# A change to a kernel

A Trainium2 kernel in Tile for eight cores. Each change is traced through the code before it is run; then its result is given, and at the end why.

## The inputs

From the reference program:

~~~python
kernel_name = 'mk_perceiver_d1_seqx_r2_924c67'
~~~

The reference program's inputs, by name, type and shape, before any split over the cores:

~~~text
x: bfloat16 [16, 128, 512]
ctx_1024: bfloat16 [16, 2048, 512]
L0_xattn_wq: bfloat16 [512, 512]
L0_xattn_bq: bfloat16 [512]
L0_xattn_wk: bfloat16 [512, 512]
L0_xattn_bk: bfloat16 [512]
L0_xattn_wv: bfloat16 [512, 512]
L0_xattn_bv: bfloat16 [512]
L0_xattn_wo: bfloat16 [512, 512]
L0_xattn_bo: bfloat16 [512]
L0_attn_ln1_scale: bfloat16 [512]
L0_attn_ln1_bias: bfloat16 [512]
L0_attn_wq: bfloat16 [512, 16, 32]
L0_attn_wk: bfloat16 [512, 16, 32]
L0_attn_wv: bfloat16 [512, 16, 32]
L0_attn_wo: bfloat16 [16, 32, 512]
L0_attn_ln2_scale: bfloat16 [512]
L0_attn_ln2_bias: bfloat16 [512]
L0_attn_w1: bfloat16 [512, 2048]
L0_attn_b1: bfloat16 [2048]
L0_attn_w2: bfloat16 [2048, 512]
L0_attn_b2: bfloat16 [512]
L0_ffn_w_gate: bfloat16 [1408, 512]
L0_ffn_w_up: bfloat16 [1408, 512]
L0_ffn_w_down: bfloat16 [512, 1408]
~~~

## The kernel

This version passes the check below.

~~~python
import concourse.bass as bass
import concourse.tile as tile
from concourse import mybir
F32 = mybir.dt.float32
BF = mybir.dt.bfloat16
ALU = mybir.AluOpType
AF = mybir.ActivationFunctionType
AX = mybir.AxisListType
ET = mybir.EngineType
ALLC = ("core_a", "core_b", "hbm")
GROUPS = [list(range(8))]
NB = 2
S = 2048
SCALE = 1.0 / (32.0 ** 0.5)
C6 = (1.0 / 6.0) * (1.0 + 2.0 ** -22)
def input_shard_spec():
    return {
        "x": (ALLC, None, None),
        "ctx_1024": (ALLC, None, None),
        "L0_ffn_w_gate": (ALLC, None),
        "L0_ffn_w_up": (ALLC, None),
        "L0_ffn_w_down": (ALLC, None),
    }
def kernel(tc, ins, outs):
    nc = tc.nc
    out = outs[0]
    V, A, P, T, SY = nc.vector, nc.scalar, nc.gpsimd, nc.tensor, nc.sync
    from contextlib import ExitStack
    with ExitStack() as st:
        sb = st.enter_context(tc.sbuf_pool(name="sb", bufs=1))
        sb2 = st.enter_context(tc.sbuf_pool(name="sb2", bufs=2))
        sbc = st.enter_context(tc.sbuf_pool(name="sbc", bufs=8))
        ps_s = st.enter_context(tc.psum_pool(name="ps_s", bufs=1))
        ps_o = st.enter_context(tc.psum_pool(name="ps_o", bufs=2))
        ps_w = st.enter_context(tc.psum_pool(name="ps_w", bufs=2))
        att = ExitStack()
        sb3 = att.enter_context(tc.sbuf_pool(name="sb3", bufs=2))
        sb4 = att.enter_context(tc.sbuf_pool(name="sb4", bufs=1))
        tp = [None, None]
        ms = st.enter_context(tc.manual_schedule(engines={ET.PE, ET.Activation, ET.DVE, ET.Pool}))
        ident = sb.tile([128, 128], BF, name="ident")
        P.memset(ident[:], 1.0)
        P.affine_select(out=ident[:], in_=ident[:], compare_op=ALU.is_equal, fill=0.0, base=0,
                        pattern=[[-1, 128]], channel_multiplier=1)
        mhalf = sb.tile([128, 2], F32, name="mhalf")
        P.memset(mhalf[:], -0.5)
        nmask = sb.tile([128, 128], BF, name="nmask")
        P.memset(nmask[:], 0.0)
        P.affine_select(out=nmask[:], in_=nmask[:], compare_op=ALU.is_ge, fill=-1e30, base=0,
                        pattern=[[1, 128]], channel_multiplier=-1)
        VVt = [sb4.tile([128, 4, 16, 33], BF, name=f"VV{i}") for i in range(2)]
        for t in VVt:
            P.memset(t[:, :, :, 32:33], 1.0)
        xs = sb.tile([128, NB, 512], BF, name="xs")
        ctx_raw = []
        def load_ctx(n, split=1):
            src = ins["ctx_1024"][n // 4, :, :].rearrange("(p n) h -> p n h", n=16)
            t = sbc.tile([128, 4, 512], BF, name="ctxraw")
            w = 4 // split
            c = n % 4
            for i in range(split):
                SY.dma_start(out=t[:, i * w:(i + 1) * w, :], in_=src[:, c * 4 + i * w:c * 4 + (i + 1) * w, :])
            ctx_raw.append(t)
        def load_w(key, rr=None):
            t = sb.tile([128, 4, 512], BF, name=dict(L0_attn_wo="w_L0_xattn_wq").get(key, "w_" + key))
            ap = ins[key]
            flat = ap.rearrange(rr) if rr else ap
            SY.dma_start(out=t[:], in_=flat.rearrange("(k p) n -> p k n", p=128))
            return t
        A.dma_start(out=xs[:], in_=ins["x"][:, :, :].rearrange("b p h -> p b h"))
        load_ctx(0, 2)
        rows = sb.tile([44, 128], BF, name="rows")
        r0 = 0
        OFF = {}
        for key, nr in [("L0_xattn_bq", 4), ("L0_xattn_bk", 4), ("L0_xattn_bv", 4), ("L0_attn_ln1_scale", 4),
                        ("L0_attn_ln1_bias", 4), ("L0_attn_ln2_scale", 4), ("L0_attn_ln2_bias", 4), ("L0_attn_b1", 16)]:
            A.dma_start(out=rows[r0:r0 + nr, :], in_=ins[key][:].rearrange("(g p) -> g p", p=128))
            OFF[key] = r0
            r0 += nr
        wk = load_w("L0_xattn_wk")
        wq = load_w("L0_xattn_wq")
        wv = load_w("L0_xattn_wv")
        for n in range(1, 4):
            load_ctx(n)
        wsh = sb.tile([128, 4096], BF, name="gat")
        gsh = wsh[0:88, 0:1024].rearrange("p (j h) -> p j h", j=2)
        ush = wsh[0:88, 1024:2048].rearrange("p (j h) -> p j h", j=2)
        dsh = wsh[0:64, 2048:3456]
        SY.dma_start(out=gsh, in_=ins["L0_ffn_w_gate"][:, :].rearrange("(p j) h -> p j h", j=2))
        SY.dma_start(out=ush, in_=ins["L0_ffn_w_up"][:, :].rearrange("(p j) h -> p j h", j=2))
        SY.dma_start(out=dsh, in_=ins["L0_ffn_w_down"][:, :])
        load_ctx(4)
        load_ctx(5)
        wo = load_w("L0_xattn_wo")
        bo_b = sb.tile([128, 512], BF, name="bo_b")
        SY.dma_start(out=bo_b[:], in_=ins["L0_xattn_bo"][:].unsqueeze(0).broadcast_to([128, 512]))
        b2_b = sb.tile([128, 512], BF, name="b2_b")
        SY.dma_start(out=b2_b[:], in_=ins["L0_attn_b2"][:].unsqueeze(0).broadcast_to([128, 512]))
        aq = load_w("L0_attn_wq", "d h m -> d (h m)")
        ak = load_w("L0_attn_wk", "d h m -> d (h m)")
        av = load_w("L0_attn_wv", "d h m -> d (h m)")
        load_ctx(6)
        load_ctx(7)
        ao = load_w("L0_attn_wo", "h m d -> (h m) d")
        w1, w2 = [], []
        for c in range(4):
            t = sbc.tile([128, 4, 512], BF, name="ctxraw")
            SY.dma_start(out=t[:], in_=ins["L0_attn_w1"][:, c * 512:(c + 1) * 512].rearrange("(k p) n -> p k n", p=128))
            w1.append(t)
        for c in range(4):
            t = sbc.tile([128, 4, 512], BF, name="ctxraw")
            SY.dma_start(out=t[:], in_=ins["L0_attn_w2"][c * 512:(c + 1) * 512, :].rearrange("(k p) n -> p k n", p=128))
            w2.append(t)
        cols = sb.tile([128, 44], F32, name="cols")
        def col(key, i):
            o = OFF[key] + i
            return cols[:, o:o + 1]
        def ln_stats(src, tag):
            st6 = sb2.tile([128, 6], F32, name="st6")
            V.bn_stats(st6[:], src)
            mv = sb2.tile([128, 2], F32, name="mv")
            V.bn_aggr(mv[:], st6[:])
            return mv
        def rstd_of(mv, specs, tag):
            n = len(specs)
            ve = sb2.tile([128, n], F32, name="ve")
            for i, (m, a) in enumerate(specs):
                V.tensor_scalar(out=ve[:, i:i + 1], in0=mv[:, 1:2], scalar1=m, scalar2=a, op0=ALU.mult, op1=ALU.add)
            r = sb2.tile([128, n], F32, name="rstd")
            P.tensor_tensor(out=r[:], in0=ve[:], in1=mhalf[:, 0:n], op=ALU.pow)
            return r
        def quant_scale(src, npart, n):
            nb = n // 16
            s3 = src.rearrange("p (b k) -> p b k", k=16)
            am = sb2.tile([npart, nb], F32, name="q_am")
            V.tensor_reduce(out=am[:], in_=s3, axis=AX.X, op=ALU.max, apply_absolute_value=True)
            sc = sb2.tile([npart, nb], F32, name="q_sc")
            V.tensor_scalar(out=sc[:], in0=am[:], scalar1=C6, scalar2=1e-12, op0=ALU.mult, op1=ALU.max)
            inv = sb2.tile([npart, nb], F32, name="q_inv")
            V.reciprocal(inv[:], sc[:])
            bc = lambda t: t[:].unsqueeze(2).broadcast_to([npart, nb, 16])
            return s3, bc(sc), bc(inv)
        def quant(src, npart, n, dst, a, m):
            s3, sc, inv = quant_scale(src, npart, n)
            a3 = a.rearrange("p (b k) -> p b k", k=16)
            V.tensor_tensor(out=a3, in0=s3, in1=inv, op=ALU.mult)
            A.activation(out=m, in_=a, func=AF.Abs, scale=4194304.0)
            V.scalar_tensor_tensor(out=a, in0=m, scalar=6291456.0, in1=a, op0=ALU.max, op1=ALU.add)
            V.scalar_tensor_tensor(out=a, in0=m, scalar=6291456.0, in1=a, op0=ALU.max, op1=ALU.subtract)
            V.scalar_tensor_tensor(out=dst.rearrange("p (b k) -> p b k", k=16), in0=a3, scalar=-1.0,
                                   in1=sc, op0=ALU.mult, op1=ALU.mult)
        def quant_pool(src, npart, n, dst, a, m):
            s3, sc, inv = quant_scale(src, npart, n)
            a3 = a.rearrange("p (b k) -> p b k", k=16)
            P.tensor_tensor(out=a3, in0=s3, in1=inv, op=ALU.mult)
            A.activation(out=m, in_=a, func=AF.Abs, scale=4194304.0)
            P.tensor_scalar(out=m, in0=m, scalar1=6291456.0, scalar2=None, op0=ALU.max)
            P.tensor_tensor(out=a, in0=a, in1=m, op=ALU.add)
            P.tensor_tensor(out=a, in0=a, in1=m, op=ALU.subtract)
            P.tensor_tensor(out=dst.rearrange("p (b k) -> p b k", k=16), in0=a3, in1=sc, op=ALU.mult)
        QT, xnTs, xns = [None, None], [None, None], [None, None]
        def q_ln(b):
            mv = ln_stats(xs[:, b, :], "q")
            r = rstd_of(mv, [(1.0, 1e-5)], "q")
            xn = xns[b] = sb2.tile([128, 512], BF, name="xn")
            V.tensor_scalar(out=xn[:], in0=xs[:, b, :], scalar1=mv[:, 0:1], scalar2=r[:, 0:1], op0=ALU.subtract, op1=ALU.mult)
        def q_tr(b):
            p = ps_w.tile([128, 4, 128], BF, name="pw")
            for i in range(4):
                T.transpose(p[:, i, :], xns[b][:, i * 128:(i + 1) * 128], ident[:])
            xnTs[b] = sb2.tile([128, 4, 128], BF, name="xnT")
            V.tensor_copy(xnTs[b][:], p[:])
        def q_mm(b):
            pq = ps_w.tile([128, 4, 128], F32, name="pw")
            for g in range(4):
                for k in range(4):
                    T.matmul(pq[:, g, :], lhsT=wq[:, k, g * 128:(g + 1) * 128], rhs=xnTs[b][:, k, :], start=(k == 0), stop=(k == 3))
            QT[b] = sb.tile([128, 4, 128], BF, name=f"QT{b}")
            for g in range(4):
                V.tensor_scalar(out=QT[b][:, g, :], in0=pq[:, g, :], scalar1=col("L0_xattn_bq", g), scalar2=None, op0=ALU.add)
        KTs, VVs, cTs, Os = {}, {}, {}, [None, None]
        def pT(n, hp):
            def f():
                if hp == 0:
                    cTs[n] = sb3.tile([128, 4, 512], BF, name="ctxT")
                p = ps_w.tile([128, 2, 512], BF, name="pw")
                for hh in range(2):
                    for j in range(4):
                        T.transpose(p[:, hh, j * 128:(j + 1) * 128],
                                    ctx_raw[n][:, j, (hp * 2 + hh) * 128:(hp * 2 + hh + 1) * 128], ident[:])
                V.tensor_copy(cTs[n][:, hp * 2:hp * 2 + 2, :], p[:])
            return f
        def pK(n, g):
            def f():
                if g == 0:
                    KTs[n] = sb3.tile([128, 4, 512], BF, name="KT")
                p = ps_w.tile([128, 512], F32, name="pw")
                for k in range(4):
                    T.matmul(p[:], lhsT=wk[:, k, g * 128:(g + 1) * 128], rhs=cTs[n][:, k, :], start=(k == 0), stop=(k == 3))
                V.tensor_scalar(out=KTs[n][:, g, :], in0=p[:], scalar1=col("L0_xattn_bk", g), scalar2=None, op0=ALU.add)
            return f
        def pV(n, j):
            def f():
                VVs[n] = VVt[n % 2]
                p = ps_w.tile([128, 512], F32, name="pw")
                for k in range(4):
                    T.matmul(p[:], lhsT=cTs[n][:, k, j * 128:(j + 1) * 128], rhs=wv[:, k, :], start=(k == 0), stop=(k == 3))
                src = p[:].rearrange("p (h d) -> p h d", d=32)
                if j % 2 == 0:
                    V.tensor_copy(VVs[n][:, j, :, 0:32], src)
                else:
                    A.copy(VVs[n][:, j, :, 0:32], src)
            return f
        def pieces(n):
            t = [pT(n + 1, 0), pT(n + 1, 1)] if n < 7 else []
            k = [pK(n, g) for g in range(4)]
            v = [pV(n, j) for j in range(4)]
            return k + [v[0]] + t[:1] + v[1:3] + t[1:] + v[3:]
        def scores(n, j):
            b = n // 4
            sps = ps_s.tile([128, 4, 512], F32, name="S")
            for g in range(4):
                for r in range(4):
                    T.matmul(sps[:, r, g * 128:(g + 1) * 128], lhsT=KTs[n][32 * r:32 * r + 32, g, j * 128:j * 128 + 128],
                             rhs=QT[b][32 * r:32 * r + 32, g, :], start=True, stop=True)
            pr = sb3.tile([128, 4, 4, 128], BF, name="Pr")
            A.activation(out=pr[:].rearrange("p r g q -> p r (g q)"), in_=sps[:], func=AF.Exp, scale=SCALE)
            return pr
        def pv(n, j, pr):
            b, kt = n // 4, (n % 4) * 4 + j
            if kt == 0:
                Os[b] = [ps_o.tile([128, 512], F32, name="Ob") for _ in range(2)]
            O = Os[b]
            for r in range(4):
                for g in range(4):
                    h = 4 * g + r
                    slot = r * 4 + g
                    o = O[slot // 8][:, (slot % 8) * 33:(slot % 8) * 33 + 33]
                    T.matmul(o, lhsT=pr[:, r, g, :], rhs=VVs[n][:, j, h, :], start=(kt == 0 and slot % 8 == 0), stop=(kt == 15),
                             skip_group_check=True)
        def heads_out(O, dst):
            d5 = dst.rearrange("p (g r d) -> p r g d", g=4, r=4)
            for bk in range(2):
                o4 = O[bk][:, 0:264].rearrange("p (s d) -> p s d", d=33)
                rl = sb2.tile([128, 8], F32, name="rl")
                V.reciprocal(rl[:], o4[:, :, 32])
                for rr in range(2):
                    V.tensor_tensor(out=d5[:, bk * 2 + rr], in0=o4[:, rr * 4:rr * 4 + 4, 0:32],
                                    in1=rl[:, rr * 4:rr * 4 + 4].unsqueeze(2).broadcast_to([128, 4, 32]), op=ALU.mult)
        wmine = sb.tile([128, 2112], BF, name="wmine")
        wall = sb.tile([128, 8, 2112], BF, name="wall")
        def ffn_weights():
            qa = sb.tile([88, 1024], F32, name="qa_w")
            qm = sb.tile([88, 1024], F32, name="qm_w")
            jobs = [(wsh[0:88, 0:1024], 88, 1024), (wsh[0:88, 1024:2048], 88, 1024),
                    (wsh[0:64, 2048:2752], 64, 704), (wsh[0:64, 2752:3456], 64, 704)]
            for i, (qd, npt, n) in enumerate(jobs):
                yield
                s3, sc, inv = quant_scale(qd, npt, n)
                a, m = qa[0:npt, 0:n], qm[0:npt, 0:n]
                a3 = a.rearrange("p (b k) -> p b k", k=16)
                P.tensor_tensor(out=a3, in0=s3, in1=inv, op=ALU.mult)
                yield
                yield
                A.activation(out=m, in_=a, func=AF.Abs, scale=4194304.0)
                P.tensor_scalar(out=m, in0=m, scalar1=6291456.0, scalar2=None, op0=ALU.max)
                P.tensor_tensor(out=a, in0=a, in1=m, op=ALU.add)
                P.tensor_tensor(out=a, in0=a, in1=m, op=ALU.subtract)
                P.tensor_tensor(out=qd.rearrange("p (b k) -> p b k", k=16), in0=a3, in1=sc, op=ALU.mult)
            yield
            for i in range(2):
                qd = wsh[0:88, i * 1024:(i + 1) * 1024]
                dst = wmine[:, i * 704:(i + 1) * 704].rearrange("p (k c j) -> p j k c", k=4, j=2)
                for j in range(2):
                    p = ps_w.tile([128, 4, 88], BF, name="pw")
                    for k in range(4):
                        T.transpose(p[:, k, :], qd[:, j * 512 + k * 128:j * 512 + (k + 1) * 128], ident[0:88, 0:88])
                    V.tensor_copy(dst[:, j], p[:])
                    yield
            yield
            yield
            dst = wmine[:, 1408:2112].rearrange("p (i d) -> p i d", d=64)
            p = ps_w.tile([128, 11, 64], BF, name="pw")
            for i in range(11):
                T.transpose(p[:, i, :], dsh[:, i * 128:(i + 1) * 128], ident[0:64, 0:64])
            V.tensor_copy(dst, p[:])
            yield
            with tc.collective(replica_groups=GROUPS, shared_outs=[wall[:]], sems=1) as cc:
                (recv,) = cc.sems
                inc = cc.remote_dma_broadcast_einops(wall[:], wmine[:], remote_sem=recv, repeat="R p f -> S p R f")
                cc.wait_inc(recv, inc, acquire=[wall[:]])
        outs_sb = sb.tile([128, NB, 512], BF, name="outs_sb")
        sbt2 = [None, None]
        def tail(b):
            sbt = tp[b]
            cnt = [0]
            def wt(sh, dt=F32):
                cnt[0] += 1
                if b == 1 and cnt[0] % 2:
                    return ps_o.tile(sh, dt, name="Ob")
                return ps_w.tile(sh, dt, name="pw")
            def tr4(src, n=4):
                p = wt([128, n, 128], BF)
                for i in range(n):
                    T.transpose(p[:, i, :], src[:, i * 128:(i + 1) * 128], ident[:])
                return p
            def affine4(dst, p, s, o):
                for k in range(4):
                    if k % 2 == 0:
                        V.tensor_scalar(out=dst[:, k, :], in0=p[:, k, :], scalar1=col(s, k), scalar2=col(o, k), op0=ALU.mult, op1=ALU.add)
                    else:
                        A.activation(out=dst[:, k, :], in_=p[:, k, :], func=AF.Identity, scale=col(s, k), bias=col(o, k))
            ao_ = sbt.tile([128, 512], BF, name="ao_")
            heads_out(Os[b], ao_[:])
            xb = sbt.tile([128, 512], F32, name="xb")
            P.tensor_tensor(out=xb[:], in0=xs[:, b, :], in1=bo_b[:], op=ALU.add)
            yield
            p = tr4(ao_[:])
            aoT = sbt.tile([128, 4, 128], BF, name="aoT")
            for k in range(4):
                if k % 2 == 0:
                    V.tensor_scalar(out=aoT[:, k, :], in0=p[:, k, :], scalar1=col("L0_xattn_bv", k), scalar2=None, op0=ALU.add)
                else:
                    A.activation(out=aoT[:, k, :], in_=p[:, k, :], func=AF.Identity, bias=col("L0_xattn_bv", k))
            yield
            pw = wt([128, 512])
            for k in range(4):
                T.matmul(pw[:], lhsT=aoT[:, k, :], rhs=wo[:, k, :], start=(k == 0), stop=(k == 3))
            x1 = sbt.tile([128, 512], F32, name="x1")
            V.tensor_tensor(out=x1[:], in0=pw[:], in1=xb[:], op=ALU.add)
            mv = ln_stats(x1[:], "l1")
            r = rstd_of(mv, [(1.0, 1e-5), (1.0 + 1e-6, 1e-11)], "l1")
            z = sbt.tile([128, 512], BF, name="z")
            V.tensor_scalar(out=z[:], in0=x1[:], scalar1=mv[:, 0:1], scalar2=r[:, 1:2], op0=ALU.subtract, op1=ALU.mult)
            y0 = sbt.tile([128, 512], F32, name="y0")
            P.tensor_scalar(out=y0[:], in0=x1[:], scalar1=mv[:, 0:1], scalar2=r[:, 0:1], op0=ALU.subtract, op1=ALU.mult)
            base = sbt.tile([128, 512], F32, name="xb")
            P.tensor_tensor(out=base[:], in0=x1[:], in1=b2_b[:], op=ALU.add)
            yield
            p = tr4(z[:])
            zT = sbt.tile([128, 4, 128], BF, name="zT")
            affine4(zT, p, "L0_attn_ln1_scale", "L0_attn_ln1_bias")
            va = sbt.tile([128, 16, 33], BF, name="va")
            P.memset(va[:, :, 32:33], 1.0)
            yield
            qk = []
            for w, nm in ((aq, "fq"), (ak, "fk")):
                pq = wt([128, 4, 128])
                for g in range(4):
                    for k in range(4):
                        T.matmul(pq[:, g, :], lhsT=w[:, k, g * 128:(g + 1) * 128], rhs=zT[:, k, :], start=(k == 0), stop=(k == 3))
                f = sbt.tile([128, 4, 128], BF, name=nm)
                V.tensor_scalar(out=f[:], in0=pq[:], scalar1=0.0, scalar2=0.001, op0=ALU.max, op1=ALU.add)
                qk.append(f)
                yield
            fq, fk = qk
            pv_ = wt([128, 512])
            for k in range(4):
                T.matmul(pv_[:], lhsT=zT[:, k, :], rhs=av[:, k, :], start=(k == 0), stop=(k == 3))
            A.copy(va[:, :, 0:32], pv_[:].rearrange("p (h d) -> p h d", d=32))
            yield
            am = sbt.tile([128, 4, 4, 128], BF, name="am")
            if b == 1:
                sps = ps_s.tile([128, 4, 512], F32, name="S")
            for rr in range(4):
                bank = sps[:, rr, :] if b == 1 else wt([128, 512])[:]
                T.matmul(bank.rearrange("p (g q) -> p g q", g=4), lhsT=ident[:], rhs=nmask[:].unsqueeze(1).broadcast_to([128, 4, 128]),
                         start=True, stop=False, skip_group_check=True)
                for g in range(4):
                    T.matmul(bank[:, g * 128:(g + 1) * 128], lhsT=fk[32 * rr:32 * rr + 32, g, :],
                             rhs=fq[32 * rr:32 * rr + 32, g, :], start=False, stop=True, skip_group_check=True)
                dst = am[:, rr].rearrange("p g q -> p (g q)")
                if rr % 2 == 0:
                    V.tensor_scalar(out=dst, in0=bank, scalar1=0.0, scalar2=None, op0=ALU.max)
                else:
                    A.activation(out=dst, in_=bank, func=AF.Relu)
                if rr == 1:
                    yield
            yield
            O = [wt([128, 512]) for _ in range(2)]
            for rr in range(4):
                for g in range(4):
                    slot = rr * 4 + g
                    T.matmul(O[slot // 8][:, (slot % 8) * 33:(slot % 8) * 33 + 33], lhsT=am[:, rr, g, :], rhs=va[:, 4 * g + rr, :],
                             start=True, stop=True, skip_group_check=True)
            at = sbt.tile([128, 512], BF, name="ao_")
            heads_out(O, at[:])
            yield
            p = tr4(at[:])
            atT = sbt.tile([128, 4, 128], BF, name="aoT")
            V.tensor_copy(atT[:, 0:2], p[:, 0:2])
            A.copy(atT[:, 2:4], p[:, 2:4])
            yield
            pw = wt([128, 512])
            for k in range(4):
                T.matmul(pw[:], lhsT=atT[:, k, :], rhs=ao[:, k, :], start=(k == 0), stop=(k == 3))
            xa = sbt.tile([128, 512], F32, name="xa")
            V.tensor_tensor(out=xa[:], in0=pw[:], in1=y0[:], op=ALU.add)
            mv = ln_stats(xa[:], "l2")
            r = rstd_of(mv, [(1.0, 1e-6)], "l2")
            y = sbt.tile([128, 512], BF, name="z")
            V.tensor_scalar(out=y[:], in0=xa[:], scalar1=mv[:, 0:1], scalar2=r[:, 0:1], op0=ALU.subtract, op1=ALU.mult)
            P.tensor_tensor(out=base[:], in0=base[:], in1=xa[:], op=ALU.add)
            yield
            p = tr4(y[:])
            yT = sbt.tile([128, 4, 128], BF, name="zT")
            affine4(yT, p, "L0_attn_ln2_scale", "L0_attn_ln2_bias")
            yield
            u = sbt.tile([128, 16, 128], BF, name="u")
            o1 = OFF["L0_attn_b1"]
            for mq in range(4):
                pm = wt([128, 4, 128])
                for mi in range(4):
                    for k in range(4):
                        T.matmul(pm[:, mi, :], lhsT=w1[mq][:, k, mi * 128:(mi + 1) * 128], rhs=yT[:, k, :], start=(k == 0), stop=(k == 3))
                V.tensor_tensor(out=u[:, mq * 4:mq * 4 + 4, :], in0=pm[:],
                                in1=cols[:, o1 + mq * 4:o1 + mq * 4 + 4].unsqueeze(2).broadcast_to([128, 4, 128]), op=ALU.add)
                if b == 1:
                    A.activation(out=u[:, mq * 4:mq * 4 + 4, :], in_=u[:, mq * 4:mq * 4 + 4, :], func=AF.Gelu_apprx_tanh)
                yield
            if b == 0:
                A.activation(out=u[:], in_=u[:], func=AF.Gelu_apprx_tanh)
                yield
            pw = wt([128, 512])
            for m in range(16):
                T.matmul(pw[:], lhsT=u[:, m, :], rhs=w2[m // 4][:, m % 4, :], start=(m == 0), stop=(m == 15))
            x2 = sbt.tile([128, 512], F32, name="x1")
            V.tensor_tensor(out=x2[:], in0=pw[:], in1=base[:], op=ALU.add)
            mv = ln_stats(x2[:], "l3")
            r = rstd_of(mv, [(1.0, 1e-5)], "l3")
            x3 = sbt.tile([128, 512], F32, name="xb")
            V.tensor_scalar(out=x3[:], in0=x2[:], scalar1=mv[:, 0:1], scalar2=r[:, 0:1], op0=ALU.subtract, op1=ALU.mult)
            xq = sbt.tile([128, 512], BF, name="z")
            qa = sbt.tile([128, 512], F32, name="xa")
            quant(x3[:], 128, 512, xq[:], qa[:], x3[:])
            yield
            p = tr4(xq[:])
            xqT = sbt.tile([128, 4, 128], BF, name="zT")
            V.tensor_copy(xqT[:, 0:2], p[:, 0:2])
            A.copy(xqT[:, 2:4], p[:, 2:4])
            yield
            hq = sbt.tile([128, 1408], BF, name="hq")
            hqT = sbt.tile([128, 11, 128], BF, name="hqT")
            hs = {}
            ptile = ps_s.tile([128, 4, 512], F32, name="S") if b == 1 else None
            def gu_mm(rp):
                pg = ptile[:, rp, 0:352] if b == 1 else wt([128, 352])[:]
                pu = wt([128, 352])
                for k in range(4):
                    T.matmul(pg.rearrange("p (a c) -> p a c", a=2), lhsT=xqT[:, k, :], rhs=wall[:, 2 * rp:2 * rp + 2, k * 176:(k + 1) * 176], start=(k == 0), stop=(k == 3))
                for k in range(4):
                    T.matmul(pu[:].rearrange("p (a c) -> p a c", a=2), lhsT=xqT[:, k, :], rhs=wall[:, 2 * rp:2 * rp + 2, 704 + k * 176:704 + (k + 1) * 176], start=(k == 0), stop=(k == 3))
                return pg, pu
            def gu_a(rp, pg, pu):
                th = sbt2[b].tile([128, 352], F32, name="th")
                A.activation(out=th[:], in_=pg, func=AF.Tanh, scale=0.5)
                h = sbt2[b].tile([128, 352], F32, name="h")
                V.scalar_tensor_tensor(out=h[:], in0=th[:], scalar=1.0, in1=pg, op0=ALU.add, op1=ALU.mult)
                V.scalar_tensor_tensor(out=h[:], in0=h[:], scalar=0.5, in1=pu[:], op0=ALU.mult, op1=ALU.mult)
                s3, sc, inv = quant_scale(h[:], 128, 352)
                a = th[:]
                P.tensor_tensor(out=a.rearrange("p (b k) -> p b k", k=16), in0=s3, in1=inv, op=ALU.mult)
                A.activation(out=h[:], in_=a, func=AF.Abs, scale=4194304.0)
                hs[rp] = (a, h[:], sc)
            def gu_b(rp):
                a, m, sc = hs[rp]
                V.scalar_tensor_tensor(out=a, in0=m, scalar=6291456.0, in1=a, op0=ALU.max, op1=ALU.add)
                V.scalar_tensor_tensor(out=a, in0=m, scalar=6291456.0, in1=a, op0=ALU.max, op1=ALU.subtract)
                V.scalar_tensor_tensor(out=hq[:, rp * 352:(rp + 1) * 352].rearrange("p (b k) -> p b k", k=16),
                                       in0=a.rearrange("p (b k) -> p b k", k=16), scalar=-1.0, in1=sc, op0=ALU.mult, op1=ALU.mult)
            def gu_t(rp):
                done, new = rp * 352 // 128, (rp + 1) * 352 // 128
                p = tr4(hq[:, done * 128:new * 128], new - done)
                if b == 0:
                    V.tensor_copy(hqT[:, done:new, :], p[:])
                else:
                    A.copy(hqT[:, done:new, :], p[:])
            if b == 0:
                for rp in range(6):
                    gu = gu_mm(rp) if rp < 4 else None
                    if 1 <= rp <= 4:
                        gu_b(rp - 1)
                    if rp < 4:
                        gu_a(rp, *gu)
                    if rp >= 2:
                        gu_t(rp - 2)
                    yield
            else:
                gus = [gu_mm(rp) for rp in range(4)]
                for rp in range(6):
                    if rp < 4:
                        gu_a(rp, *gus[rp])
                    if 1 <= rp <= 4:
                        gu_b(rp - 1)
                    if rp >= 2:
                        gu_t(rp - 2)
            pw = wt([128, 512])
            for i in range(11):
                T.matmul(pw[:], lhsT=hqT[:, i, :], rhs=wall[:, :, 1408 + i * 64:1408 + (i + 1) * 64], start=(i == 0), stop=(i == 10))
            V.tensor_tensor(out=outs_sb[:, b, :], in0=pw[:], in1=x2[:], op=ALU.add)
            yield
        def gather_out(b):
            gat = sb.tile([128, 8, 512], BF, name="gat")
            with tc.collective(replica_groups=GROUPS, shared_outs=[gat[:]], sems=1) as cc:
                (recv,) = cc.sems
                inc = cc.remote_dma_broadcast_einops(gat[:], outs_sb[:, b, :], remote_sem=recv, repeat="R p f -> S p R f")
                cc.wait_inc(recv, inc, acquire=[gat[:]])
            SY.dma_start(out=out[:, :, :].rearrange("(r b) p h -> b p r h", b=NB)[b], in_=gat[:])
        q_ln(0)
        pt = ps_w.tile([128, 44], BF, name="pw")
        T.transpose(pt[:], rows[:], ident[0:44, 0:44])
        V.tensor_copy(cols[:], pt[:])
        pT(0, 0)()
        pT(0, 1)()
        q_tr(0)
        for g in range(4):
            pK(0, g)()
        q_mm(0)
        q_ln(1)
        fw = ffn_weights()
        tA = None
        for n in range(8):
            if n == 0:
                todo = [[pV(0, j) for j in range(4)] + [pT(1, 0), pT(1, 1)]]
                nx = pieces(1)
                todo += [nx[0:3], nx[3:6], nx[6:]]
            elif n < 7:
                nx = pieces(n + 1)
                todo = [nx[0:2], nx[2:4], nx[4:7], nx[7:]]
            else:
                todo = [[], [], [], []]
            if n == 1:
                todo[0].append(lambda: q_tr(1))
                todo[1].append(lambda: q_mm(1))
            for j in range(4):
                pr = scores(n, j)
                if tA is not None:
                    next(tA, None)
                for f in todo[j]:
                    f()
                if n < 4:
                    next(fw, None)
                pv(n, j, pr)
                if tA is not None:
                    next(tA, None)
            if n == 3:
                for _ in fw:
                    pass
                tp[0] = st.enter_context(tc.sbuf_pool(name="tpA", bufs=1, side="right"))
                sbt2[0] = st.enter_context(tc.sbuf_pool(name="tpA2", bufs=1, side="right"))
                tA = tail(0)
                next(tA)
        for _ in tA:
            pass
        att.close()
        tp[1] = st.enter_context(tc.sbuf_pool(name="tpB", bufs=1, reuse_waits="tile"))
        sbt2[1] = st.enter_context(tc.sbuf_pool(name="tpB2", bufs=2, reuse_waits="tile"))
        tB = tail(1)
        gather_out(0)
        for _ in tB:
            pass
        gather_out(1)
~~~

## The check

Each version is built for the chip and then run in the instruction-level simulator with its race detector on. The run must end, and the outputs must be finite and agree with the reference within bounds. A version can fail by a data race, a semaphore race, a deadlock, NaN or inf, wrong values, a read of memory that it has not written, or a refusal by the build. The simulator fills memory that was never written with NaN and refuses most reads of bytes that still belong to an earlier tile. Tile gives a tile its slot at its first write; tiles of one tag take their slots in the order in which the code first writes them, while other ready work may be reordered; a deadlock over slots is found when the kernel is built. The race detector takes semaphore waits and drains, with what follows from them, as order. Queue order serves between TensorE's matmuls and transposes, except in the row-tile case below; on another engine it does not order a compute instruction's write after an earlier compute instruction's read, whatever the distance. It also counts as data races, when nothing orders them, two engines on one PSUM bank and 32-partition quadrant, reads included; two matmuls from different row tiles of one tiling mode into one bank and quadrant; and two Pool instructions in which different Q7 cores both read or both write the same 16 partitions, the cores being counted from each operand's start partition. A wait on an engine's compute instruction covers its earlier compute instructions. Most reads of SBUF or PSUM bytes last written under another tensor's name are refused, padding included.

## Change 1, to the kernel above

~~~diff
--- before.py
+++ after.py
@@ -30,10 +30,10 @@
         sb = st.enter_context(tc.sbuf_pool(name="sb", bufs=1))
         sb2 = st.enter_context(tc.sbuf_pool(name="sb2", bufs=2))
         sbc = st.enter_context(tc.sbuf_pool(name="sbc", bufs=8))
-        ps_s = st.enter_context(tc.psum_pool(name="ps_s", bufs=1))
         ps_o = st.enter_context(tc.psum_pool(name="ps_o", bufs=2))
         ps_w = st.enter_context(tc.psum_pool(name="ps_w", bufs=2))
         att = ExitStack()
+        ps_s = att.enter_context(tc.psum_pool(name="ps_s", bufs=1))
         sb3 = att.enter_context(tc.sbuf_pool(name="sb3", bufs=2))
         sb4 = att.enter_context(tc.sbuf_pool(name="sb4", bufs=1))
         tp = [None, None]
@@ -140,24 +140,10 @@
             V.reciprocal(inv[:], sc[:])
             bc = lambda t: t[:].unsqueeze(2).broadcast_to([npart, nb, 16])
             return s3, bc(sc), bc(inv)
-        def quant(src, npart, n, dst, a, m):
-            s3, sc, inv = quant_scale(src, npart, n)
-            a3 = a.rearrange("p (b k) -> p b k", k=16)
-            V.tensor_tensor(out=a3, in0=s3, in1=inv, op=ALU.mult)
-            A.activation(out=m, in_=a, func=AF.Abs, scale=4194304.0)
-            V.scalar_tensor_tensor(out=a, in0=m, scalar=6291456.0, in1=a, op0=ALU.max, op1=ALU.add)
-            V.scalar_tensor_tensor(out=a, in0=m, scalar=6291456.0, in1=a, op0=ALU.max, op1=ALU.subtract)
-            V.scalar_tensor_tensor(out=dst.rearrange("p (b k) -> p b k", k=16), in0=a3, scalar=-1.0,
-                                   in1=sc, op0=ALU.mult, op1=ALU.mult)
-        def quant_pool(src, npart, n, dst, a, m):
-            s3, sc, inv = quant_scale(src, npart, n)
-            a3 = a.rearrange("p (b k) -> p b k", k=16)
-            P.tensor_tensor(out=a3, in0=s3, in1=inv, op=ALU.mult)
-            A.activation(out=m, in_=a, func=AF.Abs, scale=4194304.0)
-            P.tensor_scalar(out=m, in0=m, scalar1=6291456.0, scalar2=None, op0=ALU.max)
-            P.tensor_tensor(out=a, in0=a, in1=m, op=ALU.add)
-            P.tensor_tensor(out=a, in0=a, in1=m, op=ALU.subtract)
-            P.tensor_tensor(out=dst.rearrange("p (b k) -> p b k", k=16), in0=a3, in1=sc, op=ALU.mult)
+        def quant_fin(a, m, sc, dst, E):
+            for _ in range(2):
+                V.scalar_tensor_tensor(out=a, in0=m, scalar=6291456.0, in1=a, op0=ALU.max, op1=ALU.subtract)
+            E.tensor_tensor(out=dst.rearrange("p (b k) -> p b k", k=16), in0=a.rearrange("p (b k) -> p b k", k=16), in1=sc, op=ALU.mult)
         QT, xnTs, xns = [None, None], [None, None], [None, None]
         def q_ln(b):
             mv = ln_stats(xs[:, b, :], "q")
@@ -211,11 +197,6 @@
                 else:
                     A.copy(VVs[n][:, j, :, 0:32], src)
             return f
-        def pieces(n):
-            t = [pT(n + 1, 0), pT(n + 1, 1)] if n < 7 else []
-            k = [pK(n, g) for g in range(4)]
-            v = [pV(n, j) for j in range(4)]
-            return k + [v[0]] + t[:1] + v[1:3] + t[1:] + v[3:]
         def scores(n, j):
             b = n // 4
             sps = ps_s.tile([128, 4, 512], F32, name="S")
@@ -291,14 +272,25 @@
                 cc.wait_inc(recv, inc, acquire=[wall[:]])
         outs_sb = sb.tile([128, NB, 512], BF, name="outs_sb")
         sbt2 = [None, None]
+        ps_t = [None]
         def tail(b):
             sbt = tp[b]
             cnt = [0]
             def wt(sh, dt=F32):
                 cnt[0] += 1
-                if b == 1 and cnt[0] % 2:
+                if b == 0:
+                    return ps_w.tile(sh, dt, name="pw")
+                i = cnt[0] % 4
+                if i == 1:
                     return ps_o.tile(sh, dt, name="Ob")
-                return ps_w.tile(sh, dt, name="pw")
+                if i == 3:
+                    return ps_w.tile(sh, dt, name="pw")
+                return ps_t[0].tile(sh, dt, name="pt")
+            def warm(n):
+                if b == 1:
+                    p = wt([128, 512])
+                    for _ in range(n):
+                        T.matmul(p[:], lhsT=ident[:], rhs=wo[:, 0, :], start=True, stop=True)
             def tr4(src, n=4):
                 p = wt([128, n, 128], BF)
                 for i in range(n):
@@ -306,19 +298,24 @@
                 return p
             def affine4(dst, p, s, o):
                 for k in range(4):
-                    if k % 2 == 0:
+                    if k < 2:
                         V.tensor_scalar(out=dst[:, k, :], in0=p[:, k, :], scalar1=col(s, k), scalar2=col(o, k), op0=ALU.mult, op1=ALU.add)
                     else:
                         A.activation(out=dst[:, k, :], in_=p[:, k, :], func=AF.Identity, scale=col(s, k), bias=col(o, k))
+            def halves(dst, p):
+                V.tensor_copy(dst[:, 0:2], p[:, 0:2])
+                A.copy(dst[:, 2:4], p[:, 2:4])
+            xb = sbt.tile([128, 512], F32, name="xb")
+            P.tensor_tensor(out=xb[:], in0=xs[:, b, :], in1=bo_b[:], op=ALU.add)
+            va = sbt.tile([128, 16, 33], BF, name="va")
+            P.memset(va[:, :, 32:33], 1.0)
             ao_ = sbt.tile([128, 512], BF, name="ao_")
             heads_out(Os[b], ao_[:])
-            xb = sbt.tile([128, 512], F32, name="xb")
-            P.tensor_tensor(out=xb[:], in0=xs[:, b, :], in1=bo_b[:], op=ALU.add)
             yield
             p = tr4(ao_[:])
             aoT = sbt.tile([128, 4, 128], BF, name="aoT")
             for k in range(4):
-                if k % 2 == 0:
+                if k < 2:
                     V.tensor_scalar(out=aoT[:, k, :], in0=p[:, k, :], scalar1=col("L0_xattn_bv", k), scalar2=None, op0=ALU.add)
                 else:
                     A.activation(out=aoT[:, k, :], in_=p[:, k, :], func=AF.Identity, bias=col("L0_xattn_bv", k))
@@ -326,10 +323,12 @@
             pw = wt([128, 512])
             for k in range(4):
                 T.matmul(pw[:], lhsT=aoT[:, k, :], rhs=wo[:, k, :], start=(k == 0), stop=(k == 3))
+            warm(7)
             x1 = sbt.tile([128, 512], F32, name="x1")
             V.tensor_tensor(out=x1[:], in0=pw[:], in1=xb[:], op=ALU.add)
             mv = ln_stats(x1[:], "l1")
             r = rstd_of(mv, [(1.0, 1e-5), (1.0 + 1e-6, 1e-11)], "l1")
+            yield
             z = sbt.tile([128, 512], BF, name="z")
             V.tensor_scalar(out=z[:], in0=x1[:], scalar1=mv[:, 0:1], scalar2=r[:, 1:2], op0=ALU.subtract, op1=ALU.mult)
             y0 = sbt.tile([128, 512], F32, name="y0")
@@ -340,8 +339,6 @@
             p = tr4(z[:])
             zT = sbt.tile([128, 4, 128], BF, name="zT")
             affine4(zT, p, "L0_attn_ln1_scale", "L0_attn_ln1_bias")
-            va = sbt.tile([128, 16, 33], BF, name="va")
-            P.memset(va[:, :, 32:33], 1.0)
             yield
             qk = []
             for w, nm in ((aq, "fq"), (ak, "fk")):
@@ -360,23 +357,19 @@
             A.copy(va[:, :, 0:32], pv_[:].rearrange("p (h d) -> p h d", d=32))
             yield
             am = sbt.tile([128, 4, 4, 128], BF, name="am")
-            if b == 1:
-                sps = ps_s.tile([128, 4, 512], F32, name="S")
             for rr in range(4):
-                bank = sps[:, rr, :] if b == 1 else wt([128, 512])[:]
-                T.matmul(bank.rearrange("p (g q) -> p g q", g=4), lhsT=ident[:], rhs=nmask[:].unsqueeze(1).broadcast_to([128, 4, 128]),
+                bank = wt([128, 512])
+                T.matmul(bank[:].rearrange("p (g q) -> p g q", g=4), lhsT=ident[:], rhs=nmask[:].unsqueeze(1).broadcast_to([128, 4, 128]),
                          start=True, stop=False, skip_group_check=True)
                 for g in range(4):
                     T.matmul(bank[:, g * 128:(g + 1) * 128], lhsT=fk[32 * rr:32 * rr + 32, g, :],
                              rhs=fq[32 * rr:32 * rr + 32, g, :], start=False, stop=True, skip_group_check=True)
                 dst = am[:, rr].rearrange("p g q -> p (g q)")
                 if rr % 2 == 0:
-                    V.tensor_scalar(out=dst, in0=bank, scalar1=0.0, scalar2=None, op0=ALU.max)
+                    V.tensor_scalar(out=dst, in0=bank[:], scalar1=0.0, scalar2=None, op0=ALU.max)
                 else:
-                    A.activation(out=dst, in_=bank, func=AF.Relu)
-                if rr == 1:
-                    yield
-            yield
+                    A.activation(out=dst, in_=bank[:], func=AF.Relu)
+                yield
             O = [wt([128, 512]) for _ in range(2)]
             for rr in range(4):
                 for g in range(4):
@@ -388,19 +381,20 @@
             yield
             p = tr4(at[:])
             atT = sbt.tile([128, 4, 128], BF, name="aoT")
-            V.tensor_copy(atT[:, 0:2], p[:, 0:2])
-            A.copy(atT[:, 2:4], p[:, 2:4])
+            halves(atT, p)
             yield
             pw = wt([128, 512])
             for k in range(4):
                 T.matmul(pw[:], lhsT=atT[:, k, :], rhs=ao[:, k, :], start=(k == 0), stop=(k == 3))
+            warm(7)
             xa = sbt.tile([128, 512], F32, name="xa")
             V.tensor_tensor(out=xa[:], in0=pw[:], in1=y0[:], op=ALU.add)
             mv = ln_stats(xa[:], "l2")
             r = rstd_of(mv, [(1.0, 1e-6)], "l2")
+            P.tensor_tensor(out=base[:], in0=base[:], in1=xa[:], op=ALU.add)
+            yield
             y = sbt.tile([128, 512], BF, name="z")
             V.tensor_scalar(out=y[:], in0=xa[:], scalar1=mv[:, 0:1], scalar2=r[:, 0:1], op0=ALU.subtract, op1=ALU.mult)
-            P.tensor_tensor(out=base[:], in0=base[:], in1=xa[:], op=ALU.add)
             yield
             p = tr4(y[:])
             yT = sbt.tile([128, 4, 128], BF, name="zT")
@@ -424,39 +418,52 @@
             pw = wt([128, 512])
             for m in range(16):
                 T.matmul(pw[:], lhsT=u[:, m, :], rhs=w2[m // 4][:, m % 4, :], start=(m == 0), stop=(m == 15))
+                if m == 7:
+                    yield
+            if b == 1:
+                dm = sb2.tile([128, 1], F32, name="dm")
+                A.activation(out=dm[:], in_=cols[:, 0:1], func=AF.Silu)
+            warm(20)
             x2 = sbt.tile([128, 512], F32, name="x1")
             V.tensor_tensor(out=x2[:], in0=pw[:], in1=base[:], op=ALU.add)
             mv = ln_stats(x2[:], "l3")
             r = rstd_of(mv, [(1.0, 1e-5)], "l3")
+            yield
             x3 = sbt.tile([128, 512], F32, name="xb")
             V.tensor_scalar(out=x3[:], in0=x2[:], scalar1=mv[:, 0:1], scalar2=r[:, 0:1], op0=ALU.subtract, op1=ALU.mult)
             xq = sbt.tile([128, 512], BF, name="z")
             qa = sbt.tile([128, 512], F32, name="xa")
-            quant(x3[:], 128, 512, xq[:], qa[:], x3[:])
+            s3, sc, inv = quant_scale(x3[:], 128, 512)
+            yield
+            V.tensor_tensor(out=qa[:].rearrange("p (b k) -> p b k", k=16), in0=s3, in1=inv, op=ALU.mult)
+            A.activation(out=x3[:], in_=qa[:], func=AF.Abs, scale=4194304.0)
+            yield
+            quant_fin(qa[:], x3[:], sc, xq[:], V)
             yield
             p = tr4(xq[:])
             xqT = sbt.tile([128, 4, 128], BF, name="zT")
-            V.tensor_copy(xqT[:, 0:2], p[:, 0:2])
-            A.copy(xqT[:, 2:4], p[:, 2:4])
+            halves(xqT, p)
             yield
             hq = sbt.tile([128, 1408], BF, name="hq")
             hqT = sbt.tile([128, 11, 128], BF, name="hqT")
             hs = {}
-            ptile = ps_s.tile([128, 4, 512], F32, name="S") if b == 1 else None
             def gu_mm(rp):
-                pg = ptile[:, rp, 0:352] if b == 1 else wt([128, 352])[:]
-                pu = wt([128, 352])
-                for k in range(4):
-                    T.matmul(pg.rearrange("p (a c) -> p a c", a=2), lhsT=xqT[:, k, :], rhs=wall[:, 2 * rp:2 * rp + 2, k * 176:(k + 1) * 176], start=(k == 0), stop=(k == 3))
-                for k in range(4):
-                    T.matmul(pu[:].rearrange("p (a c) -> p a c", a=2), lhsT=xqT[:, k, :], rhs=wall[:, 2 * rp:2 * rp + 2, 704 + k * 176:704 + (k + 1) * 176], start=(k == 0), stop=(k == 3))
+                pg, pu = wt([128, 352]), wt([128, 352])
+                for p, o in ((pg, 0), (pu, 704)):
+                    for k in range(4):
+                        T.matmul(p[:].rearrange("p (a c) -> p a c", a=2), lhsT=xqT[:, k, :],
+                                 rhs=wall[:, 2 * rp:2 * rp + 2, o + k * 176:o + (k + 1) * 176], start=(k == 0), stop=(k == 3))
                 return pg, pu
             def gu_a(rp, pg, pu):
                 th = sbt2[b].tile([128, 352], F32, name="th")
-                A.activation(out=th[:], in_=pg, func=AF.Tanh, scale=0.5)
                 h = sbt2[b].tile([128, 352], F32, name="h")
-                V.scalar_tensor_tensor(out=h[:], in0=th[:], scalar=1.0, in1=pg, op0=ALU.add, op1=ALU.mult)
-                V.scalar_tensor_tensor(out=h[:], in0=h[:], scalar=0.5, in1=pu[:], op0=ALU.mult, op1=ALU.mult)
+                if b == 0:
+                    A.activation(out=th[:], in_=pg[:], func=AF.Tanh, scale=0.5)
+                    V.scalar_tensor_tensor(out=h[:], in0=th[:], scalar=1.0, in1=pg[:], op0=ALU.add, op1=ALU.mult)
+                    V.scalar_tensor_tensor(out=h[:], in0=h[:], scalar=0.5, in1=pu[:], op0=ALU.mult, op1=ALU.mult)
+                else:
+                    A.activation(out=th[:], in_=pg[:], func=AF.Silu)
+                    V.tensor_tensor(out=h[:], in0=th[:], in1=pu[:], op=ALU.mult)
                 s3, sc, inv = quant_scale(h[:], 128, 352)
                 a = th[:]
                 P.tensor_tensor(out=a.rearrange("p (b k) -> p b k", k=16), in0=s3, in1=inv, op=ALU.mult)
@@ -464,17 +471,14 @@
                 hs[rp] = (a, h[:], sc)
             def gu_b(rp):
                 a, m, sc = hs[rp]
-                V.scalar_tensor_tensor(out=a, in0=m, scalar=6291456.0, in1=a, op0=ALU.max, op1=ALU.add)
-                V.scalar_tensor_tensor(out=a, in0=m, scalar=6291456.0, in1=a, op0=ALU.max, op1=ALU.subtract)
-                V.scalar_tensor_tensor(out=hq[:, rp * 352:(rp + 1) * 352].rearrange("p (b k) -> p b k", k=16),
-                                       in0=a.rearrange("p (b k) -> p b k", k=16), scalar=-1.0, in1=sc, op0=ALU.mult, op1=ALU.mult)
+                quant_fin(a, m, sc, hq[:, rp * 352:(rp + 1) * 352], P if b == 1 and rp < 3 else V)
             def gu_t(rp):
                 done, new = rp * 352 // 128, (rp + 1) * 352 // 128
                 p = tr4(hq[:, done * 128:new * 128], new - done)
-                if b == 0:
-                    V.tensor_copy(hqT[:, done:new, :], p[:])
-                else:
-                    A.copy(hqT[:, done:new, :], p[:])
+                A.copy(hqT[:, done:new, :], p[:])
+            def down(rp, pw):
+                for i in range(rp * 352 // 128, (rp + 1) * 352 // 128):
+                    T.matmul(pw[:], lhsT=hqT[:, i, :], rhs=wall[:, :, 1408 + i * 64:1408 + (i + 1) * 64], start=(i == 0), stop=(i == 10))
             if b == 0:
                 for rp in range(6):
                     gu = gu_mm(rp) if rp < 4 else None
@@ -482,9 +486,15 @@
                         gu_b(rp - 1)
                     if rp < 4:
                         gu_a(rp, *gu)
+                    yield
                     if rp >= 2:
                         gu_t(rp - 2)
                     yield
+                pw = wt([128, 512])
+                for rp in range(4):
+                    down(rp, pw)
+                    if rp == 1:
+                        yield
             else:
                 gus = [gu_mm(rp) for rp in range(4)]
                 for rp in range(6):
@@ -494,9 +504,11 @@
                         gu_b(rp - 1)
                     if rp >= 2:
                         gu_t(rp - 2)
-            pw = wt([128, 512])
-            for i in range(11):
-                T.matmul(pw[:], lhsT=hqT[:, i, :], rhs=wall[:, :, 1408 + i * 64:1408 + (i + 1) * 64], start=(i == 0), stop=(i == 10))
+                    if rp == 2:
+                        pw = wt([128, 512])
+                    if rp >= 3:
+                        down(rp - 3, pw)
+                down(3, pw)
             V.tensor_tensor(out=outs_sb[:, b, :], in0=pw[:], in1=x2[:], op=ALU.add)
             yield
         def gather_out(b):
@@ -519,30 +531,30 @@
         q_ln(1)
         fw = ffn_weights()
         tA = None
+        def ta(p):
+            if tA is not None and (n >= 6 or p % 2 == 1):
+                next(tA, None)
         for n in range(8):
-            if n == 0:
-                todo = [[pV(0, j) for j in range(4)] + [pT(1, 0), pT(1, 1)]]
-                nx = pieces(1)
-                todo += [nx[0:3], nx[3:6], nx[6:]]
-            elif n < 7:
-                nx = pieces(n + 1)
-                todo = [nx[0:2], nx[2:4], nx[4:7], nx[7:]]
-            else:
-                todo = [[], [], [], []]
-            if n == 1:
-                todo[0].append(lambda: q_tr(1))
-                todo[1].append(lambda: q_mm(1))
+            nk = [[], [0], [1], [2, 3]] if n < 7 else [[], [], [], []]
             for j in range(4):
                 pr = scores(n, j)
-                if tA is not None:
-                    next(tA, None)
-                for f in todo[j]:
-                    f()
+                ta(0)
+                pV(n, j)()
                 if n < 4:
                     next(fw, None)
+                ta(1)
+                if j == 0 and n < 7:
+                    pT(n + 1, 0)()
+                    pT(n + 1, 1)()
+                for g in nk[j]:
+                    pK(n + 1, g)()
+                if n == 2 and j == 0:
+                    q_tr(1)
+                if n == 2 and j == 1:
+                    q_mm(1)
+                ta(2)
                 pv(n, j, pr)
-                if tA is not None:
-                    next(tA, None)
+                ta(3)
             if n == 3:
                 for _ in fw:
                     pass
@@ -550,11 +562,12 @@
                 sbt2[0] = st.enter_context(tc.sbuf_pool(name="tpA2", bufs=1, side="right"))
                 tA = tail(0)
                 next(tA)
-        for _ in tA:
-            pass
+        left = sum(1 for _ in tA)
+        print("tail A steps left", left)
         att.close()
         tp[1] = st.enter_context(tc.sbuf_pool(name="tpB", bufs=1, reuse_waits="tile"))
         sbt2[1] = st.enter_context(tc.sbuf_pool(name="tpB2", bufs=2, reuse_waits="tile"))
+        ps_t[0] = st.enter_context(tc.psum_pool(name="ps_t", bufs=4, reuse_waits="tile"))
         tB = tail(1)
         gather_out(0)
         for _ in tB:
~~~

### Trace

1. The diff, in order.
 - `ps_s` (tag `S`, 4 banks) moves from `st` into `att`.
 - `quant` and `quant_pool` go; `quant_fin` comes. `pieces` goes.
 - The tail's `wt` gets a four-way rotation for b=1 over `ps_o`, `ps_w` and a new `ps_t` (tag `pt`, 4 banks). `warm` adds dummy matmuls.
 - `affine4` and `aoT` split k as 0,1 / 2,3. `xb` and `va` are written earlier. More yields appear.
 - The `am` banks come from `wt`, and `S` is gone from the tail.
 - `dm` and Silu appear for b=1. `gu_b` may finish on Pool. `down` is cut into parts.
 - The main loop issues `pV(n, j)` in its own j, prepares n+1 from j=0, and moves `q_tr(1)` and `q_mm(1)` to n=2. `ta` paces tail A.

2. PSUM space. During attention: `ps_o` 2 + `ps_w` 2 + `ps_s` 4 = 8 banks. `att.close()` drops 4 before `ps_t` takes 4, so 8 again; the Trainium skill gives 8 banks per partition. `ps_s` is the topmost PSUM pool when it closes. The first write of each `pt` bank must follow the last exp read of `S`; `reuse_waits="tile"` keeps that wait, in the form `tpB` uses. New SBUF is `dm`, 4 bytes padded to 32, times 2 slots.

3. `quant_fin` arithmetic. With M = max(m, 6291456), pass one gives fl(M − a) and pass two gives M − fl(M − a), which is a rounded to M's grid with its own sign. The old pair gave the negative and multiplied by −1; the new one multiplies by `sc` directly. For a = 0.7, M = 1.5·2^22 has spacing 0.5: M − 0.7 rounds to M − 0.5, and the second pass gives 0.5. For a = 5, M = 5·2^22 has spacing 2; M − 5 is a tie between M − 4 and M − 6, and both old and new round to an even mantissa, 4. Only values within a hair of a power of two differ by sign. Values agree.

4. Main loop data.
 - n=0: `pT(0,*)` and `pK(0,*)` precede it. At j=0, `pV(0,0)` writes `VVt[0][:,0]`, then `pv` reads that j.
 - `pT(1,0)` takes the second `ctxT` slot. At n=1, `pT(2,0)` takes the slot of `cTs[0]`, whose last reader `pV(0,3)` is already issued.
 - `KTs[n+1]` is first written at j=1 by g=0, and g=2,3 at j=3, so all four precede `scores(n+1,0)`. `KTs[n-1]` was last read at `scores(n-1,3)`.
 - n=7 skips pT and pK but still runs `pV(7,j)`.
 - Column 32 of `VVt` keeps its memset ones. `QT[1]`, written at n=2, is first needed at n=4.

5. DMA slots. `ao` reuses the `wq` slot (`bufs=1`), so its load waits for `q_mm(1)`, now at n=2, j=1. All ctx loads are issued before `ao` on SY, so nothing attention needs sits behind it. `w2[3]` takes the slot of `ctx_raw[7]`, freed by `pT(7,1)` at n=6, j=0. Could tail A need it on PE before that? This needs the yield count.

6. Tail A yields for b=0: heads 1, aoT 2, l1 statistics 3, z/base 4, zT 5, fq and fk 6–7, va 8, am 9–12, at 13, atT 14, l2 15, y 16, yT 17, up-projection 18–21, gelu 22, m==7 at 23, l3 at 24. One step is taken at n=3. n=4 and n=5 take two per j: up to 9, then 17. n=6 takes four per j: 18–21 at j=0, 22–25 at j=1. The m=12..15 matmuls lie in step 24, at j=1 in `ta(2)`; `pT(7,1)` was issued at j=0. No cycle.

7. Does `pw`, now held across the m==7 yield, starve the two `pw` slots? Step 23 is `ta(1)` of n=6, j=1; before step 24 only `pK(7,0)` allocates, and it fits the other slot. The later b=0 `down` yield: steps 25–28 are quantisation and transpose, 29–40 the six double steps, 41 the half `down`, 42 the end. n=7 starts at 34, so 41 is `ta(3)` of j=1 and 42 is `ta(0)` of j=2, with only `scores` between. `scores` uses `S`. `gu_mm` takes both slots, and `gu_a` reads both in the same segment. No starvation. Steps end at 42 of 49 available, so the final drain finds nothing left.

8. Values held across new yields: `mv`, `r`, `sc` and `inv` in `sb2` (2 slots). From n=4 to the end of tail A the main loop calls neither `ln_stats` nor `quant_scale`, and `ffn_weights` was drained at n=3. They stay live.

9. b=1 banks. `Ob` first goes to tile 1, after `heads_out(Os[1])` has read both `Ob` slots. `gus` asks for eight tiles: any eight consecutive counts give 2 `Ob`, 2 `pw`, 4 `pt`, exactly the slots. The ninth (`gu_t(0)`) and the tenth (`pw`) take the banks of rp 0, read by `gu_a(0)`; the eleventh to thirteenth take those of `gu_a(1)` and `gu_a(2)`, all issued earlier. `pw` stays held while these move, but nothing asks for a third tile in a two-slot pool before a release.

10. `warm`: p is fresh, `ident` and `wo` are SBUF bf16, and the output is one bank of 512 fp32. Repeated start=True writes come from one engine at one full row tile, so queue order serves. Nobody reads p, so no value changes. Are the `am` banks exposed to row-tile conflict? Each bank has the K=128 mask matmul and then one rr only; the next rr in a reused bank follows the Relu/max read of the previous tile.

11. `gu_a`/`gu_b` for b=1. Silu(g)·u equals (tanh(g/2)+1)·g·0.5·u. ACT reads `pg` and DVE reads `pu`, in different banks. The order is a0, a1, b0, a2, b1: `th`, `h` and `q_sc` have two slots, and a2's slots are freed by b0, whose last instruction is the Pool multiply issued before a2. That multiply reads only SBUF, legal for Pool, and starts at partition 0 like its neighbours. `dm` reads `cols`, written long before.

12. `gu_t` reads hq columns 0–256, 256–640, 640–1024 and 1024–1408; the finished extents are 352, 704, 1056 and 1408. `down` covers i 0–1, 2–4, 5–7, 8–10, each after its `gu_t`, with start at 0 and stop at 10.

13. Tag reuse in the tail with one slot includes `xb`→`base`→`x3`, `z`→`y`→`xq`, `xa`→`qa`, `x1`→`x2`. Each earlier tile's last read is issued before its successor's first write, with the moved `xb` and `base` lines included. `halves` has two engines on one bank, which Tile orders. Removed names have no remaining caller.

14. Weighing. No access was found unordered, no slot cycle, no unwritten read, no changed value. The riskiest new access is the first write of a `pt` bank over `S`; the wait for the bank's earlier users, which `ps_t[0] = st.enter_context(tc.psum_pool(name="ps_t", bufs=4, reuse_waits="tile"))` keeps, closes it. A small residue is the builder's treatment of that option on PSUM. The forecast is a pass.

Verdict before the run: it passes the check (chance of passing: 82 in 100).

### Result

The version passed the check.

## Why change 1 passed

A near version deadlocked:

~~~text
concourse.bass_interp.DeadlockException: Deadlock detected!
Tile ctxraw_200 (needed by I-201, InstDMACopy from kernel.py::112) is waiting for a slot of tag 'ctxraw' (without tag= or offset=, a tile's tag is its name) of pool 'sbc' (bufs=8); all of that tag's slots are held by ctxraw_182, ctxraw_186, ctxraw_188, ctxraw_190, ctxraw_192, ctxraw_194, ctxraw_196, ctxraw_198.
If the tiles on a line above must be live at the same time, raise bufs= for their tag or give some of them another tag.
Core 0, ins I-1857, InstMatmult from kernel.py::420 deadlocked waiting for instruction I-201, InstDMACopy from kernel.py::112 to complete in instruction I-1857
[cut]
~~~

From that version to this one:

~~~diff
--- before.py
+++ after.py
@@ -485,7 +485,7 @@
                     if 1 <= rp <= 4:
                         gu_b(rp - 1)
-                    yield
                     if rp < 4:
                         gu_a(rp, *gu)
+                    yield
                     if rp >= 2:
                         gu_t(rp - 2)
@@ -532,6 +532,6 @@
         fw = ffn_weights()
         tA = None
-        def ta():
-            if tA is not None:
+        def ta(p):
+            if tA is not None and (n >= 6 or p % 2 == 1):
                 next(tA, None)
         for n in range(8):
@@ -539,9 +539,9 @@
             for j in range(4):
                 pr = scores(n, j)
-                ta()
+                ta(0)
                 pV(n, j)()
                 if n < 4:
                     next(fw, None)
-                ta()
+                ta(1)
                 if j == 0 and n < 7:
                     pT(n + 1, 0)()
@@ -553,7 +553,7 @@
                 if n == 2 and j == 1:
                     q_mm(1)
-                ta()
+                ta(2)
                 pv(n, j, pr)
-                ta()
+                ta(3)
             if n == 3:
                 for _ in fw:
~~~

The fragile place is where tail A meets the shared weight slots. `sbc` has eight `ctxraw` slots for eight context tiles, four `w1` tiles and four `w2` tiles, so `w2[3]` takes the slot of `ctx_raw[7]`, which `pT(7,0)` and `pT(7,1)` release at n=6, j=0. Tail A's 24th step holds the matmuls m=12 to 15 that read `w2[3]`.

In the passing version `next(tA)` gives one step at n=3, and `if tA is not None and (n >= 6 or p % 2 == 1)` gives eight at n=4 and eight at n=5. Steps 18 to 21 fall at n=6, j=0, and step 24 at n=6, j=1, behind both transposes on TensorE.

The near version advanced four steps per j from n=4: 17 done after n=4, so step 24 fell at n=5, j=1. The moved `yield` comes after step 24 and does not change where that step falls. TensorE, manually scheduled, then met the `w2[3]` matmul before the transposes that free its slot. The message fits: `I-1857`, an `InstMatmult`, waits for DMA `I-201` into `ctxraw_200`. Counting loads by id, the holders are likely `ctx_raw[7]` (`ctxraw_182`), the four `w1` tiles and `w2[0]` to `w2[2]`. The deciding rule comes from the code's slot order and the message.

On a chip. No chip run of this version is shown, and a pass in the simulator leaves that open.

The trace in hindsight. The forecast was right. Steps 5 and 6 decided it: step 5 asked whether tail A needs `w2[3]` before `pT(7,1)`, and step 6 counted the yields and put step 24 at n=6, j=1. Recounted, the 42 steps, the 49 available and the `pw` overlap of step 7 all hold. 

The pass settles, for the simulator, step 14's doubt about `reuse_waits` on the `pt` banks. Step 14 ranked that bank reuse as the riskiest access; the near run shows the pacing was at least as delicate. Step 2's reading of that option rested on the form that `tpB` uses.

To carry over. When a change alters how fast an interleaved generator advances, count its yields against the loop that frees its buffers. Check that each load waiting on a reused slot has its releasing reader ahead of its consumer on the same in-order engine.
